# A change to a kernel

A Trainium2 kernel in raw Bass. Each change is traced through the code before it is run; then its result is given, and at the end why.

## The inputs

From the reference program:

~~~python
kernel_name = 'mk_gnn_resnorm_d4_gnn_r64_7ea764'
~~~

The reference program's inputs, by name, type and shape:

~~~text
x: float32 [50000, 96]
src: int32 [25000]
dst: int32 [25000]
edge_attr_17: float32 [25000, 17]
L0_gnn_W1: float32 [96, 17]
L0_gnn_b1: float32 [96]
L0_gnn_W2: float32 [96, 96]
L0_gnn_b2: float32 [96]
L0_gnn_Ws: float32 [96, 96]
L0_gnn_bs: float32 [96]
L0_gnn_Wn: float32 [96, 96]
L0_gnn_bn: float32 [96]
L3_gnn_W1: float32 [96, 96]
L3_gnn_b1: float32 [96]
L3_gnn_W2: float32 [96, 96]
L3_gnn_b2: float32 [96]
L3_gnn_prelu_a: float32 [96]
~~~

## The kernel

This version passes the check below. Parts that the changes do not touch are left out, as marked.

~~~python
from contextlib import ExitStack
import concourse.bass as bass
import numpy as np
from concourse import mybir
fp32 = mybir.dt.float32
bf16 = mybir.dt.bfloat16
i32 = mybir.dt.int32
ALU = mybir.AluOpType
ACT = mybir.ActivationFunctionType
AXX = mybir.AxisListType.X
N, E, D, ED = 50000, 25000, 96, 17
P = 128
EP = P - 1
U = 8
H = U // 2
NI = -(-(-(-E // EP)) // U)
NT = NI * U
UP = 10
CH = NT // 2
FULL = E // EP
REST = E - FULL * EP
PAD = 65000.0
BIG = 1 << 20
TROWS = P * NT
LO = 256
HP = 98
NODES = HP * 2 * LO
MAGIC = 12582912.0
MF = 8
F_IN, F_OUT, F_DEND, F_SSTART, F_L2, F_L1 = range(6)
R_KEY, R_COL, R_W, R_L1, R_TGT = range(5)
NP_ = 125
NJ = N // NP_
J = 8
NG = NJ // J
ZROWS = LO
# ... lines 37 to 40 left out
def hold(eng, sem, value, turns):
    eng.wait_ge(sem, value)
    eng.sem_inc(turns, 1)
class Signal:
    def __init__(self, sem, first):
        self.sem, self.at = sem, first
class Chain:
    def __init__(self, eng, sem):
        self.eng, self.sem, self.n = eng, sem, 0
# ... lines 50 to 53 left out
class Program:
    def __init__(self, nc, ctx, ins, out):
        self.nc, self.ctx, self.i, self.out = nc, ctx, ins, out
        self.turns = self.sem("turns_pool")
        self.turns_act = self.sem("turns_act")
        self.turns_dve = self.sem("turns_dve")
        self.turns_sp = self.sem("turns_sp")
# ... lines 61 to 63 left out
    def sem(self, name):
        return self.ctx.enter_context(self.nc.semaphore(name))
    def shared(self, name, dma=False, pool_dma=False):
        if name not in self.counters:
            self.counters[name] = Signal(self.sem(name), 0 if pool_dma else 16 if dma else 1)
            if not pool_dma:
                self.fresh.append(self.counters[name])
        return self.counters[name]
    def start(self, eng):
        for s in self.fresh:
            eng.sem_inc(s.sem, s.at)
        self.fresh = []
    def dram(self, name, shape, dt=fp32):
        return self.nc.dram_tensor(name, shape, dt).ap()
    def build(self):
        nc, ctx = self.nc, self.ctx
        def sb(name, shape, dt=fp32):
            return ctx.enter_context(nc.sbuf_tensor(name, shape, dt))
        self.bank = [ctx.enter_context(nc.psum_tensor(f"bank{b}", [P, 512], fp32)) for b in range(8)]
        self.ident = sb("ident", [P, P])
        self.src_i = sb("src_i", [P, NT], i32)
        self.dst_i = sb("dst_i", [P, NT], i32)
# ... lines 86 to 95 left out
        self.l1 = [sb(f"l1_{k}", [P, NT], i32) for k in range(2)]
# ... lines 97 to 99 left out
        self.brow_d = self.dram("brow_d", [NT, P])
        self.brow_s = self.dram("brow_s", [NT, P])
        self.srow = self.dram("srow", [NT, P])
        self.hrow = self.dram("hrow", [NT, P])
        self.meta = self.dram("meta", [NODES, MF])
        self.rec = self.dram("rec", [TROWS, MF])
        self.agg_d = self.dram("agg_d", [N, D])
        self.agg_s = self.dram("agg_s", [N, D])
        self.x1 = self.dram("x1", [N, D])
        self.tab1 = self.dram("tab1", [2 * TROWS + ZROWS, D])
        self.tab2 = self.dram("tab2", [2 * TROWS + N, D])
        self.xp = self.dram("xp", [P, NT * D])
        self.x3 = self.dram("x3", [N, D])
        self.z1 = self.dram("z1", [N, D])
# ... lines 114 to 151 stand in the diff
            self.passes("l3a", "plain", self.z1)
            self.dense("d3")
            self.passes("l3b", "plain", self.z2)
        self.dense("d4")
    def load_edges(self):
        nc, i = self.nc, self.i
        with ExitStack() as s:
            def tmp(name, shape, dt=fp32):
                return s.enter_context(nc.sbuf_tensor(name, shape, dt))
# ... lines 161 to 171 left out
            def _(pool):
                nc.gpsimd.memset(self.ident[:, :], 0.0).then_inc(identity, 1)
                pool.wait_ge(identity, 1)
                nc.gpsimd.affine_select(out=self.ident[:, :], in_=self.ident[:, :], compare_op=ALU.not_equal, fill=1.0,
                                        base=0, pattern=[[-1, P]], channel_multiplier=1).then_inc(identity, 1)
# ... lines 177 to 222 left out
            def _(pe):
                pe.wait_ge(identity, 2)
                pe.wait_ge(made, 1)
                for k in range(2):
                    for c in range(2):
                        nc.tensor.transpose(self.bank[2 * k + c][:, 0:CH], rowf[k][:, c, :],
                                            self.ident[0:CH, 0:CH]).then_inc(turned, 1)
# ... lines 230 to 232 left out
            def tmp(name, shape, dt=fp32):
                return s.enter_context(nc.sbuf_tensor(name, shape, dt))
# ... lines 235 to 261 left out
            def steps(eng, body):
                body(0, 0)
                with eng.Fori(0, (NI - 3) // 2) as k:
                    body(k * 2 + 1, 1)
                    body(k * 2 + 2, 0)
                body(NI - 2, 1)
                body(NI - 1, 0)
# ... lines 269 to 282 left out
                def body(n, b):
                    for u in range(U):
                        hold(pool, rounded.sem, rounded.at + n * U + (u + 1), self.turns)
                        if not (isinstance(n, int) and n * U + u < 2):
                            hold(pool, looked.sem, looked.at + n * U + (u - 1), self.turns)
                        nc.gpsimd.tensor_sub(fine[u % 2][:, :], snap[u % 2][:, :], coarse[u % 2][:, :]
                                             ).then_inc(split.sem, 1)
# ... lines 290 to 298 left out
                def body(n, b):
                    if not (isinstance(n, int) and n == 0):
                        sp.wait_ge(nears.sem, nears.at + n * U)
                        sp.sem_inc(self.turns_sp, 1)
                    if not (isinstance(n, int) and n == NI - 1):
                        load(n + 1, 1 - b)
# ... lines 305 to 424 left out
            def tmp(name, shape, dt=fp32):
                return s.enter_context(nc.sbuf_tensor(name, shape, dt))
# ... lines 427 to 450 left out
            def _(pe):
                for k in range(2):
                    pe.wait_ge(totals, k + 1)
                    nc.tensor.matmul(self.bank[2 + k][0:HP, 0:1], tri[:, :], cum[:, M - 1:M], start=True,
                                     stop=True).then_inc(offs, 1)
# ... lines 456 to 489 left out
            def _(sp):
                sp.wait_ge(made, 1)
                sp.dma_start(self.meta.rearrange("(p m) f -> p (m f)", p=HP),
                             record[:, :, :].rearrange("p m f -> p (m f)")).then_inc(stored, 16)
                sp.dma_start(self.dinv_n.rearrange("(p m) f -> p (m f)", p=HP), dinv[:, :]).then_inc(stored, 16)
                sp.wait_ge(stored, 32)
    def gather_rows(self, name, table, index, width, to, copy=None, clear=()):
# ... lines 497 to 537 left out
            def _(dve):
                if clear:
                    nc.vector.memset(zero[:, :], 0.0).then_inc(blank, 1)
                dve.sem_inc(moved.sem, 2)
                with dve.Fori(0, NI) as n:
                    for h in range(2):
                        for u in range(h * H, (h + 1) * H):
                            hold(dve, filled[u].sem, filled[u].at + n * 16 + 16, self.turns_dve)
                        nc.vector.tensor_copy(to[:, bass.ds((n * U + h * H) * width, H * width)],
                                              self.G[:, h * H * width:(h + 1) * H * width]).then_inc(moved.sem, 1)
            if copy is not None:
                @block.sync
                def _(sp):
                    sp.wait_ge(moved.sem, moved.at + 2 * NI + 2)
                    sp.dma_start(copy, to[:, :]).then_inc(stored.sem, 16)
                    sp.wait_ge(stored.sem, stored.at + 16)
        for u in range(U):
            filled[u].at += 16 * NI
        picked.at += 2 * NI
# ... lines 557 to 562 stand in the diff
            def tmp(name, shape, dt=fp32):
                return s.enter_context(nc.sbuf_tensor(name, shape, dt))
            valid, rank, a, b, c, edge = (tmp(n, [P, NT]) for n in ("valid", "rank", "wa", "wb", "wc", "edge"))
            record, blank = tmp("edge_record", [P, NT, MF]), tmp("blank_record", [P, NT, MF])
            row = tmp("record_row", [P, NT], i32)
            ring = tmp("record_ring", [P, U * MF])
            ms = self.ms[:, :].rearrange("p (t f) -> p t f", f=MF)
# ... lines 570 to 576 left out
            def _(act):
                act.wait_ge(roots, 1)
                for x in (a, b, c):
# ... lines 580 to 588 stand in the diff
                link = Chain(dve, chain)
                link(v.memset(blank[:, :, :], 0.0))
# ... lines 591 to 642 left out
                with dve.Fori(1, NI) as n:
                    for h in range(2):
                        hold(dve, sent[h].sem, sent[h].at + n * 16 * H, self.turns_dve)
# ... lines 646 to 652 stand in the diff
                with pool.Fori(0, NI) as n:
                    for h in range(2):
# ... lines 655 to 658 left out
                        for u in range(h * H, (h + 1) * H):
                            nc.gpsimd.indirect_dma_start(
                                out=self.rec, out_offset=bass.IndirectOffsetOnAxis(ap=self.cur[:, u:u + 1], axis=0),
                                in_=ring[:, u * MF:(u + 1) * MF], in_offset=None, bounds_check=TROWS - 1,
# ... lines 663 to 669 stand in the diff
                return s.enter_context(nc.sbuf_tensor(name, shape, dt))
            got = tmp("records", [P, NT, MF])
            step = tmp("record_step", [P, NT])
            rowb = tmp("rowb_s", [CH, 2, P])
            landed, keyed, turned, made, stored, chain = (self.sem(f"order_{n}") for n in
# ... lines 675 to 680 stand in the diff
                sp.wait_ge(made, 1)
                sp.dma_start(self.brow_s.rearrange("(c p) q -> p c q", c=2), rowb[:, :, :]).then_inc(stored, 16)
                sp.wait_ge(stored, 16)
            @block.vector
            def _(dve):
# ... lines 686 to 703 left out
                dve.sem_inc(made, 1)
            @block.tensor
            def _(pe):
                pe.wait_ge(keyed, 1)
# ... lines 708 to 820 stand in the diff
        tables = {"power": self.tab1, "smooth": self.tab2}.get(mode)
        table_at = N if mode == "smooth" else 0
        first = {"mul": self.i["x"], "plain": table, "power": self.x1,
# ... lines 824 to 834 left out
        landed = [self.shared(f"pass_landed{h}", True) for h in range(2)]
# ... lines 836 to 839 left out
        O, G = self.O, self.G
        U, H, NI = UP, UP // 2, NT // UP
        main, carry = self.bank[0:H], self.bank[H:H + 2]
        HD = H * D
# ... lines 844 to 852 left out
        def at_cols(start, size):
            return slice(start, start + size) if isinstance(start, int) else bass.ds(start, size)
        with ExitStack() as s:
            def tmp(n, shape, dt=fp32):
                return s.enter_context(nc.sbuf_tensor(f"{name}_{n}", shape, dt))
# ... lines 858 to 1095 left out
        gated.at += tiles * (mode == "mul")
        linked.at += 1 + 2 * smooth
        selfed.at += tiles * smooth
        for h in range(2):
            updated[h].at += K * NI * update
# ... lines 1101 to 1107 stand in the diff
        R4 = 4
        x2 = self.tab2[0:N, :]
        first = {"d0": i["x"], "d1": self.x1, "d2": x2, "d3": self.z1, "d4": self.z2}[kind]
        agg = self.agg_s if kind == "d1" else self.agg_d
        norm_to = {"d0": self.x1, "d1": x2, "d2": self.x3, "d4": self.out}.get(kind)
# ... lines 1113 to 1126 stand in the diff
        rows = lambda t: t.rearrange("(p j) d -> p (j d)", p=NP_)
        LMAX = 8
        def run(eng, parts):
            def turn(it, j):
# ... lines 1131 to 1142 left out
        with ExitStack() as s:
            def tmp(n, shape, dt=fp32):
                return s.enter_context(nc.sbuf_tensor(f"{kind}_{n}", shape, dt))
            X, A, Rr = tmp("X", [NP_, B * W]), tmp("A", [NP_, B * W]), tmp("R", [NP_, B * W])
            if normed:
                C, Q = tmp("C", [NP_, B * W]), tmp("Q", [NP_, B * W])
# ... lines 1149 to 1164 left out
            def v2(x, b):
                return x[:, b * W:(b + 1) * W]
            def v3(x, b):
                return v2(x, b).rearrange("p (j d) -> p j d", d=D)
# ... lines 1169 to 1172 left out
            def data(sg, g, b, m=1):
                return sg.at + (g - b) * (16 // B) * m + 16 * m
            def before(sg, g, b, m=1):
                return sg.at + (g - b) * (16 // B) * m
            if True:
                def load(g, b):
                    eng = nc.sync
                    hold(eng, read.sem, read.at + g + 1, self.turns_sp)
# ... lines 1181 to 1188 stand in the diff
                    cols = bass.ds(g * W, W) if not isinstance(g, int) else slice(g * W, (g + 1) * W)
                    eng.dma_start(rows(norm_to)[:, cols], v2(C, b)).then_inc(stored[b].sem, 16)
                def store_z(g, b):
                    eng = nc.sync
                    hold(eng, kept.sem, kept.at + g * 2 + 2 + 4, self.turns_sp)
                    cols = bass.ds(g * W, W) if not isinstance(g, int) else slice(g * W, (g + 1) * W)
# ... lines 1195 to 1197 left out
            def _(sp):
                n = 0
                with nc.allow_non_contiguous_dma(reason="weights are transposed once"):
# ... lines 1201 to 1213 left out
                    if conv:
                        weight(dinv[:, :], self.dinv_n[0:N, :].rearrange("(p j) a -> p (j a)", p=NP_))
                        weight(bias[:, :], i["c1" if kind == "d3" else "c2"].partition_broadcast(NP_))
# ... lines 1217 to 1224 stand in the diff
                for b in range(B):
                    groups = len(range(b, NG, B))
                    if normed:
                        sp.wait_ge(stored[b].sem, stored[b].at + 16 * groups)
                    if product_to is not None:
                        sp.wait_ge(zstored[b].sem, zstored[b].at + 16 * groups)
            mm_from = {"d0": 2, "d2": 7, "d3": 4}.get(kind)
            @block.tensor
            def _(pe):
# ... lines 1234 to 1238 left out
                def turn(g, b):
                    if kind == "d0":
                        pe.wait_ge(landed[b].sem, data(landed[b], g, b, 2))
                        sources = (X, A)
                    elif kind == "d2":
                        pe.wait_ge(divided.sem, divided.at + g + 1 + B)
                        sources = (C,)
                    else:
                        pe.wait_ge(active.sem, active.at + g + 1)
# ... lines 1248 to 1255 stand in the diff
                                                           src[:, c0:c0 + D], self.ident[0:NP_, 0:NP_])
                            last.then_inc(turned.sem, 1)
# ... lines 1258 to 1270 stand in the diff
                            if kind == "d0":
                                nc.tensor.matmul(o, xt[:, r:r + NP_], wa[:, :], start=True, stop=False)
                                last = nc.tensor.matmul(o, at_[:, r:r + NP_], wb[:, :], start=False, stop=True)
# ... lines 1274 to 1289 stand in the diff
                                                 ).then_inc(copied.sem, 1)
                            k += 1
                def square(g, b):
                    act.wait_ge(centred.sem, centred.at + g + 1 + B)
# ... lines 1294 to 1303 left out
                def keep(g, b):
                    b2 = b % 2
                    act.wait_ge(product.sem, product.at + g + 1 + 2)
                    act.wait_ge(zstored[b].sem, before(zstored[b], g, b))
                    for half in range(2):
# ... lines 1309 to 1319 stand in the diff
                    parts.append((mm_from, copy))
# ... lines 1321 to 1326 stand in the diff
                if kind == "d0":
                    nc.vector.memset(xt[D:D + 2, :], 1.0).then_inc(const.sem, 1)
                else:
                    dve.sem_inc(const.sem, 1)
                dve.sem_inc(read.sem, B)
                dve.sem_inc(spread.sem, B)
# ... lines 1333 to 1339 stand in the diff
                        done[0] += 1
                        ins.then_inc(inner.sem, 1)
                        dve.wait_ge(inner.sem, inner.at + g * steps + done[0])
# ... lines 1343 to 1355 left out
                    elif kind == "d1":
                        dve.wait_ge(scaled.sem, scaled.at + g + 1)
                        link(v.scalar_tensor_tensor(out=v2(Rr, b), in0=v2(X, b), scalar=1.0 + 0.1 / THETA,
                                                    in1=v2(A, b), op0=ALU.mult, op1=ALU.add))
                    elif kind == "d2":
# ... lines 1361 to 1383 stand in the diff
                def variance(g, b):
                    dve.wait_ge(squared.sem, squared.at + g + 1)
                    dve.wait_ge(rooted.sem, rooted.at + g + 1)
                    nc.vector.tensor_reduce(out=var[:, b * J:(b + 1) * J], in_=v3(Q, b), axis=AXX, op=ALU.add
                                            ).then_inc(spread.sem, 1)
                def invert(g, b):
# ... lines 1390 to 1408 stand in the diff
                        hold(pool, copied.sem, copied.at + g * 2 + 2, self.turns)
                    pool.wait_ge(summed.sem, summed.at + g + 1)
                    nc.gpsimd.tensor_tensor(out=v3(C, b), in0=v3(Rr, b), in1=per_row(mean, b), op=ALU.add
                                            ).then_inc(centred.sem, 1)
                def divide(g, b):
# ... lines 1414 to 1420 stand in the diff
        n_src = 2 if kind == "d0" else 1
# ... lines 1422 to 1428 stand in the diff
        copied.at += 2 * B + (2 * n_src * NG if mm_from is not None else 0)
        kept.at += 4 + 2 * NG * (product_to is not None)
# ... lines 1431 to 1433 left out
            sg.at += (NG + B) * normed
        if mm_from is not None:
# ... lines 1436 to 1446 stand in the diff
    ins = dict(x=x, src=src, dst=dst, ea=edge_attr_17, W1=W1, b1=b1, W2=W2, b2=b2, Ws=Ws, bs=bs, Wn=Wn, bn=bn,
               V1=V1, c1=c1, V2=V2, c2=c2, prelu_a=prelu_a)
# ... lines 1449 to 1453 left out
def kernel(**inputs):
# ... lines 1455 to 1460 left out
    for name in _INS:
        a = _np.ascontiguousarray(inputs[name])
        arrays[f"in_{name}_dram"] = a
        args.append(nc.dram_tensor(f"in_{name}_dram", a.shape, _mybir.dt.from_np(a.dtype), kind="ExternalInput").ap())
    for i, (shape, dtype) in enumerate(_OUTS):
        dt = _mybir.dt.from_np(_np.dtype(dtype))
        args.append(nc.dram_tensor(f"out_{i}_dram", shape, dt, kind="ExternalOutput").ap())
# ... lines 1468 to 1470 left out
~~~

## The check

Each version is built for the chip and then run in the instruction-level simulator with its race detector on. The run must end, and the outputs must be finite and agree with the reference within bounds. A version can fail by a data race, a semaphore race, a deadlock, NaN or inf, wrong values, a read of memory that it has not written, or a refusal by the build. The simulator fills memory that was never written with NaN and refuses most reads of bytes that still belong to an earlier tile. The race detector takes semaphore waits and drains, with what follows from them, as order. Queue order serves between TensorE's matmuls and transposes, except in the row-tile case below; on another engine it does not order a compute instruction's write after an earlier compute instruction's read, whatever the distance. It also counts as data races, when nothing orders them, two engines on one PSUM bank and 32-partition quadrant, reads included; two matmuls from different row tiles of one tiling mode into one bank and quadrant; and two Pool instructions in which different Q7 cores both read or both write the same 16 partitions, the cores being counted from each operand's start partition. A wait on an engine's compute instruction covers its earlier compute instructions. Most reads of SBUF or PSUM bytes last written under another tensor's name are refused, padding included.

## Change 1, to the kernel above

~~~diff
--- before.py
+++ after.py
@@ -114,38 +114,33 @@
         self.z2 = self.dram("z2", [N, D])
         self.dinv_n = self.dram("dinv_n", [NODES, 1])
         with ExitStack() as s:
-            def tmp(name, shape, dt=fp32):
-                return s.enter_context(nc.sbuf_tensor(name, shape, dt))
-            self.src_f = tmp("src_f", [P, NT])
-            self.load_edges()
-            self.cnt = tmp("cnt", [P, NT])
-            self.ms = tmp("ms", [P, NT * MF])
-            self.md = tmp("md", [P, NT * MF])
-            self.count_edges()
-            self.gather_rows("ms", self.meta, self.src_i, MF, self.ms, clear=(
-                (self.agg_d, NP_), (self.agg_s, NP_), (self.tab1[2 * TROWS:2 * TROWS + ZROWS, :], P)))
-            self.gather_rows("md", self.meta, self.dst_i, MF, self.md, clear=(
-                (self.tab1[TROWS:2 * TROWS, :], P), (self.tab2[N:N + 2 * TROWS, :], P)))
-            self.edge_records()
-        self.load_records()
+            self.T = s.enter_context(nc.sbuf_tensor("T0", [P, NT * D], fp32))
+            with ExitStack() as s2:
+                def tmp(name, shape, dt=fp32):
+                    return s2.enter_context(nc.sbuf_tensor(name, shape, dt))
+                self.src_f = tmp("src_f", [P, NT])
+                self.load_edges()
+                self.cnt = tmp("cnt", [P, NT])
+                self.ms = tmp("ms", [P, NT * MF])
+                self.md = tmp("md", [P, NT * MF])
+                self.count_edges()
+                self.gather_rows("ms", self.meta, self.src_i, MF, self.ms, clear=(
+                    (self.agg_d, NP_), (self.agg_s, NP_), (self.tab1[2 * TROWS:2 * TROWS + ZROWS, :], P)))
+                self.gather_rows("md", self.meta, self.dst_i, MF, self.md, clear=(
+                    (self.tab1[TROWS:2 * TROWS, :], P), (self.tab2[N:N + 2 * TROWS, :], P)))
+                self.edge_records()
+            self.rows = s.enter_context(nc.sbuf_tensor("rows_l0", [P, NT * P], fp32))
+            self.load_records(self.brow_d)
+            self.passes("l0", "mul")
         with ExitStack() as s:
-            self.rows = s.enter_context(nc.sbuf_tensor("rows_l0", [P, NT * P], fp32))
-            self.T = s.enter_context(nc.sbuf_tensor("T0", [P, NT * D], fp32))
-            self.load_keys(self.brow_d)
-            self.edge_mlp()
-            self.passes("l0", "mul")
-        self.dense("d0")
-        with ExitStack() as s:
-            self.rows = s.enter_context(nc.sbuf_tensor("rows_l1", [P, NT * P], fp32))
-            self.T = s.enter_context(nc.sbuf_tensor("T1", [P, NT * D], fp32))
-            self.load_keys(self.brow_s)
-            self.passes("l1", "power")
-        self.dense("d1")
-        with ExitStack() as s:
-            self.rows = s.enter_context(nc.sbuf_tensor("rows_l2", [P, NT * P], fp32))
+            self.rows = s.enter_context(nc.sbuf_tensor("rows", [P, NT * P], fp32))
+            self.dense("d0", self.brow_s)
+            with ExitStack() as s2:
+                self.T = s2.enter_context(nc.sbuf_tensor("T1", [P, NT * D], fp32))
+                self.passes("l1", "power")
+            self.dense("d1", self.brow_d)
             with ExitStack() as s2:
                 self.T = s2.enter_context(nc.sbuf_tensor("T2", [P, NT * D], fp32))
-                self.load_keys(self.brow_d)
                 self.gather_rows("t2", self.tab2, self.dst_i, D, self.T, self.xp)
                 self.passes("l2", "smooth")
             self.dense("d2")
@@ -557,6 +552,99 @@
         moved.at += 2 * NI + 2
         stored.at += 16 * (copy is not None)
         cleared.at += 16 * clears
+    def edge_mlp(self, s, block):
+        nc, i = self.nc, self.i
+        def tmp(name, shape, dt=fp32):
+            return s.enter_context(nc.sbuf_tensor(name, shape, dt))
+        def at_cols(start, size):
+            return slice(start, start + size) if isinstance(start, int) else bass.ds(start, size)
+        C = ED + 1
+        w1 = tmp("w1a", [C, D])
+        w2 = tmp("w2a", [D + 1, D])
+        ea = tmp("ea", [P, 2, U * C])
+        eat = tmp("eat", [C, U * P])
+        hid = tmp("hid", [D + 1, U * P])
+        weights, blank, in0, in1 = (self.sem(f"mlp_{n}") for n in ("weights", "blank", "in0", "in1"))
+        turned, copied, hidden, rect, product, kept = (
+            self.shared(f"mlp_{n}") for n in ("turned", "copied", "hidden", "rect", "product", "kept"))
+        landed = (in0, in1)
+        of = i["ea"]
+        def steps(eng, body):
+            with eng.Fori(0, NI // 2) as k:
+                body(k * 2, 0)
+                body(k * 2 + 1, 1)
+            body(NI - 1, 0)
+        @block.sync
+        def _(sp):
+            with nc.allow_non_contiguous_dma(reason="weights are transposed once"):
+                sp.dma_start(w1[0:ED, :], i["W1"].rearrange("c k -> k c")).then_inc(weights, 16)
+                sp.dma_start(w1[ED:C, :], i["b1"].rearrange("(a c) -> a c", a=1)).then_inc(weights, 16)
+                sp.dma_start(w2[0:D, :], i["W2"].rearrange("c k -> k c")).then_inc(weights, 16)
+                sp.dma_start(w2[D:D + 1, :], i["b2"].rearrange("(a c) -> a c", a=1)).then_inc(weights, 16)
+                sp.wait_ge(blank, 2)
+                def body(n, b):
+                    v = ea[:, b, :].rearrange("p (t c) -> p t c", c=C)
+                    sp.wait_ge(turned.sem, turned.at + n * 2 + 2)
+                    if isinstance(n, int):
+                        first = n * U * EP
+                        full = (E - first) // EP
+                        sp.dma_start(v[1:P, 0:full, 0:ED], of[first:first + full * EP, :].rearrange(
+                            "(t q) c -> q t c", q=EP)).then_inc(landed[b], 16)
+                        sp.dma_start(v[1:REST + 1, full:full + 1, 0:ED], of[first + full * EP:E, :].rearrange(
+                            "(t q) c -> q t c", t=1)).then_inc(landed[b], 16)
+                    else:
+                        sp.dma_start(v[1:P, :, 0:ED], of[bass.ds(n * (U * EP), U * EP), :].rearrange(
+                            "(t q) c -> q t c", q=EP)).then_inc(landed[b], 16)
+                steps(sp, body)
+        @block.vector
+        def _(dve):
+            for b in range(2):
+                nc.vector.memset(ea[:, b, :], 1.0).then_inc(blank, 1)
+            nc.vector.memset(hid[D:D + 1, :], 1.0).then_inc(blank, 1)
+        @block.tensor
+        def _(pe):
+            pe.sem_inc(turned.sem, 4)
+            pe.wait_ge(weights, 64)
+            pe.wait_ge(blank, 3)
+            def body(n, b):
+                pe.wait_ge(landed[b], 16 * (n // 2 + 2) if isinstance(n, int) else (n - b) * 8 + 16)
+                for k in range(2):
+                    pe.wait_ge(copied.sem, copied.at + n * 2)
+                    for u in range(k * H, (k + 1) * H):
+                        last = nc.tensor.transpose(self.bank[k][0:C, (u - k * H) * P:(u - k * H + 1) * P],
+                                                   ea[:, b, u * C:(u + 1) * C], self.ident[:, :])
+                    last.then_inc(turned.sem, 1)
+                for k in range(2):
+                    pe.wait_ge(copied.sem, copied.at + n * 2 + k + 1)
+                    pe.wait_ge(rect.sem, rect.at + n * 2)
+                    nc.tensor.matmul(self.bank[2 + k][0:D, :], w1[:, :], eat[:, k * H * P:(k + 1) * H * P],
+                                     start=True, stop=True).then_inc(hidden.sem, 1)
+                for k in range(2):
+                    pe.wait_ge(rect.sem, rect.at + n * 2 + k + 1)
+                    pe.wait_ge(kept.sem, kept.at + n * 2)
+                    for u in range(k * H, (k + 1) * H):
+                        last = nc.tensor.matmul(self.bank[4 + k][:, (u - k * H) * D:(u - k * H + 1) * D],
+                                                hid[:, u * P:(u + 1) * P], w2[:, :], start=True, stop=True)
+                    last.then_inc(product.sem, 1)
+            steps(pe, body)
+        @block.scalar
+        def _(act):
+            def body(n, b):
+                for k in range(2):
+                    act.wait_ge(turned.sem, turned.at + n * 2 + k + 5)
+                    act.wait_ge(hidden.sem, hidden.at + n * 2)
+                    nc.scalar.activation(eat[:, k * H * P:(k + 1) * H * P], self.bank[k][0:C, :],
+                                         ACT.Copy).then_inc(copied.sem, 1)
+                for k in range(2):
+                    act.wait_ge(hidden.sem, hidden.at + n * 2 + k + 1)
+                    act.wait_ge(product.sem, product.at + n * 2)
+                    nc.scalar.activation(hid[0:D, k * H * P:(k + 1) * H * P], self.bank[2 + k][0:D, :],
+                                         ACT.Relu).then_inc(rect.sem, 1)
+                for k in range(2):
+                    hold(act, product.sem, product.at + n * 2 + k + 1, self.turns_act)
+                    nc.scalar.activation(self.T[:, at_cols((n * U + k * H) * D, H * D)],
+                                         self.bank[4 + k][:, 0:H * D], ACT.Copy).then_inc(kept.sem, 1)
+            steps(act, body)
     def edge_records(self):
         nc = self.nc
         with ExitStack() as s:
@@ -580,9 +668,11 @@
                     nc.scalar.activation(x[:, :], x[:, :], ACT.Sqrt).then_inc(rooted, 1)
             @block.sync
             def _(sp):
+                self.start(sp)
                 sp.wait_ge(blanked, 1)
                 sp.dma_start(self.rec.rearrange("(p t) f -> p (t f)", p=P),
                              blank[:, :, :].rearrange("p t f -> p (t f)")).then_inc(stored, 16)
+            self.edge_mlp(s, block)
             @block.vector
             def _(dve):
                 v = nc.vector
@@ -646,7 +736,6 @@
                         fill_ring(n, h)
             @block.gpsimd
             def _(pool):
-                self.start(pool)
                 nc.gpsimd.iota(edge[:, :], pattern=[[EP, NT]], base=-1, channel_multiplier=1,
                                allow_small_or_imprecise_dtypes=True).then_inc(const, 1)
                 pool.wait_ge(stored, 16)
@@ -663,7 +752,7 @@
                                 oob_is_err=False).then_inc(sent[h].sem, 16)
                 for h in range(2):
                     pool.wait_ge(sent[h].sem, sent[h].at + 16 * H * NI)
-    def load_records(self):
+    def load_records(self, brow):
         nc = self.nc
         with ExitStack() as s:
             def tmp(name, shape, dt=fp32):
@@ -675,6 +764,11 @@
                                                           ("landed", "keyed", "turned", "made", "stored", "chain"))
             tiles = bass.AP(self.rec.tensor, 0, [[MF, P], [EP * MF, NT], [1, MF]])
             block = s.enter_context(nc.Block())
+            @block.scalar
+            def _(act):
+                keys_there = self.load_keys(act, brow)
+                self.start(act)
+                act.wait_ge(*keys_there)
             @block.sync
             def _(sp):
                 sp.dma_start(got[:, :, :], tiles).then_inc(landed, 16)
@@ -708,113 +802,12 @@
                 for c in range(2):
                     nc.tensor.transpose(self.bank[c][0:CH, 0:P], self.key_s[:, c * CH:(c + 1) * CH],
                                         self.ident[:, :]).then_inc(turned, 1)
-    def load_keys(self, brow):
-        nc = self.nc
-        landed = self.shared("keys_landed", True)
-        with nc.Block() as block:
-            @block.sync
-            def _(sp):
-                self.start(sp)
-                sp.dma_start(self.rows[:, :], brow.rearrange("t q -> (t q)").partition_broadcast(P)
-                             ).then_inc(landed.sem, 16)
-                sp.wait_ge(landed.sem, landed.at + 16)
-        landed.at += 16
-    def edge_mlp(self):
-        nc, i = self.nc, self.i
-        with ExitStack() as s:
-            def tmp(name, shape, dt=fp32):
-                return s.enter_context(nc.sbuf_tensor(name, shape, dt))
-            C = ED + 1
-            w1 = tmp("w1a", [C, D])
-            w2 = tmp("w2a", [D + 1, D])
-            ea = tmp("ea", [P, 2, U * C])
-            eat = tmp("eat", [C, U * P])
-            hid = tmp("hid", [D + 1, U * P])
-            weights, blank, in0, in1 = (self.sem(f"mlp_{n}") for n in ("weights", "blank", "in0", "in1"))
-            turned, copied, hidden, rect, product, kept = (
-                self.shared(f"mlp_{n}") for n in ("turned", "copied", "hidden", "rect", "product", "kept"))
-            landed = (in0, in1)
-            of = i["ea"]
-            block = s.enter_context(nc.Block())
-            def steps(eng, body):
-                with eng.Fori(0, NI // 2) as k:
-                    body(k * 2, 0)
-                    body(k * 2 + 1, 1)
-                body(NI - 1, 0)
-            @block.sync
-            def _(sp):
-                self.start(sp)
-                with nc.allow_non_contiguous_dma(reason="weights are transposed once"):
-                    sp.dma_start(w1[0:ED, :], i["W1"].rearrange("c k -> k c")).then_inc(weights, 16)
-                    sp.dma_start(w1[ED:C, :], i["b1"].rearrange("(a c) -> a c", a=1)).then_inc(weights, 16)
-                    sp.dma_start(w2[0:D, :], i["W2"].rearrange("c k -> k c")).then_inc(weights, 16)
-                    sp.dma_start(w2[D:D + 1, :], i["b2"].rearrange("(a c) -> a c", a=1)).then_inc(weights, 16)
-                    sp.wait_ge(blank, 2)
-                    def body(n, b):
-                        v = ea[:, b, :].rearrange("p (t c) -> p t c", c=C)
-                        sp.wait_ge(turned.sem, turned.at + n * 2 + 2)
-                        if isinstance(n, int):
-                            first = n * U * EP
-                            full = (E - first) // EP
-                            sp.dma_start(v[1:P, 0:full, 0:ED], of[first:first + full * EP, :].rearrange(
-                                "(t q) c -> q t c", q=EP)).then_inc(landed[b], 16)
-                            sp.dma_start(v[1:REST + 1, full:full + 1, 0:ED], of[first + full * EP:E, :].rearrange(
-                                "(t q) c -> q t c", t=1)).then_inc(landed[b], 16)
-                        else:
-                            sp.dma_start(v[1:P, :, 0:ED], of[bass.ds(n * (U * EP), U * EP), :].rearrange(
-                                "(t q) c -> q t c", q=EP)).then_inc(landed[b], 16)
-                    steps(sp, body)
-            @block.vector
-            def _(dve):
-                for b in range(2):
-                    nc.vector.memset(ea[:, b, :], 1.0).then_inc(blank, 1)
-                nc.vector.memset(hid[D:D + 1, :], 1.0).then_inc(blank, 1)
-                def body(n, b):
-                    for k in range(2):
-                        dve.wait_ge(product.sem, product.at + n * 2 + k + 1)
-                        nc.vector.tensor_copy(self.T[:, bass.ds((n * U + k * H) * D, H * D)],
-                                              self.bank[4 + k][:, 0:H * D]).then_inc(kept.sem, 1)
-                steps(dve, body)
-            @block.tensor
-            def _(pe):
-                pe.sem_inc(turned.sem, 4)
-                pe.wait_ge(weights, 64)
-                pe.wait_ge(blank, 3)
-                def body(n, b):
-                    pe.wait_ge(landed[b], 16 * (n // 2 + 2) if isinstance(n, int) else (n - b) * 8 + 16)
-                    for k in range(2):
-                        pe.wait_ge(copied.sem, copied.at + n * 2)
-                        for u in range(k * H, (k + 1) * H):
-                            last = nc.tensor.transpose(self.bank[k][0:C, (u - k * H) * P:(u - k * H + 1) * P],
-                                                       ea[:, b, u * C:(u + 1) * C], self.ident[:, :])
-                        last.then_inc(turned.sem, 1)
-                    for k in range(2):
-                        pe.wait_ge(copied.sem, copied.at + n * 2 + k + 1)
-                        pe.wait_ge(rect.sem, rect.at + n * 2)
-                        nc.tensor.matmul(self.bank[2 + k][0:D, :], w1[:, :], eat[:, k * H * P:(k + 1) * H * P],
-                                         start=True, stop=True).then_inc(hidden.sem, 1)
-                    for k in range(2):
-                        pe.wait_ge(rect.sem, rect.at + n * 2 + k + 1)
-                        pe.wait_ge(kept.sem, kept.at + n * 2)
-                        for u in range(k * H, (k + 1) * H):
-                            last = nc.tensor.matmul(self.bank[4 + k][:, (u - k * H) * D:(u - k * H + 1) * D],
-                                                    hid[:, u * P:(u + 1) * P], w2[:, :], start=True, stop=True)
-                        last.then_inc(product.sem, 1)
-                steps(pe, body)
-            @block.scalar
-            def _(act):
-                def body(n, b):
-                    for k in range(2):
-                        act.wait_ge(turned.sem, turned.at + n * 2 + k + 5)
-                        act.wait_ge(hidden.sem, hidden.at + n * 2)
-                        nc.scalar.activation(eat[:, k * H * P:(k + 1) * H * P], self.bank[k][0:C, :],
-                                             ACT.Copy).then_inc(copied.sem, 1)
-                    for k in range(2):
-                        act.wait_ge(hidden.sem, hidden.at + n * 2 + k + 1)
-                        act.wait_ge(product.sem, product.at + n * 2)
-                        nc.scalar.activation(hid[0:D, k * H * P:(k + 1) * H * P], self.bank[2 + k][0:D, :],
-                                             ACT.Relu).then_inc(rect.sem, 1)
-                steps(act, body)
+    def load_keys(self, eng, brow):
+        keys = self.shared("keys_landed", True)
+        eng.dma_start(self.rows[:, :], brow.rearrange("t q -> (t q)").partition_broadcast(P)
+                      ).then_inc(keys.sem, 16)
+        keys.at += 16
+        return keys.sem, keys.at
     def passes(self, name, mode, table=None):
         nc = self.nc
         K = {"mul": 1, "plain": 1, "power": K1, "smooth": K2}[mode]
@@ -1101,7 +1094,7 @@
             stored[h].at += (K - 1) * 16 * NI
             sent[h].at += 16 * H * NI
             landed[h].at += K * NI * 16 * (mode == "smooth")
-    def dense(self, kind):
+    def dense(self, kind, brow=None):
         nc, i = self.nc, self.i
         W = J * D
         B = 4
@@ -1113,14 +1106,16 @@
         product_to = {"d2": self.z1, "d3": self.z2}.get(kind)
         normed = norm_to is not None
         conv = kind in ("d3", "d4")
-        loads = 3 if kind == "d4" else 2
+        loads = 2
         names = ("read", "turned", "copied", "product", "summed", "centred", "squared", "spread", "rooted", "inverted", "divided",
-                 "shifted", "scaled", "active", "kept", "inner")
+                 "shifted", "scaled", "active", "kept", "inner", "averaged", "added", "totalled")
         sig = {n: self.shared(f"dense_{n}") for n in names}
-        read, turned, copied, product, summed, centred, squared, spread, rooted, inverted, divided, shifted, scaled, active, kept, inner = (
+        read, turned, copied, product, summed, centred, squared, spread, rooted, inverted, divided, shifted, scaled, active, kept, inner, averaged, added, totalled = (
             sig[n] for n in names)
         landed = [self.shared(f"dense_landed{b}", True) for b in range(B)]
         stored = [self.shared(f"dense_stored{b}", True) for b in range(B)]
+        x3_there = [self.shared(f"dense_x3_{b}", True) for b in range(B)]
+        late = 2 if kind == "d4" else 0
         zstored = [self.shared(f"dense_zstored{b}", True) for b in range(B)]
         wts = self.shared("dense_weights", True)
         const = self.shared("dense_const")
@@ -1181,8 +1176,10 @@
                     cols = bass.ds(g * W, W) if not isinstance(g, int) else slice(g * W, (g + 1) * W)
                     eng.dma_start(v2(X, b), rows(first)[:, cols]).then_inc(landed[b].sem, 16)
                     eng.dma_start(v2(A, b), rows(agg)[:, cols]).then_inc(landed[b].sem, 16)
-                    if kind == "d4":
-                        eng.dma_start(v2(X3, b), rows(self.x3)[:, cols]).then_inc(landed[b].sem, 16)
+                def load_x3(g, b):
+                    hold(nc.sync, added.sem, added.at + g + 1, self.turns_sp)
+                    cols = bass.ds(g * W, W) if not isinstance(g, int) else slice(g * W, (g + 1) * W)
+                    nc.sync.dma_start(v2(X3, b), rows(self.x3)[:, cols]).then_inc(x3_there[b].sem, 16)
                 def store(g, b):
                     eng = nc.sync
                     hold(eng, divided.sem, divided.at + g + 1 + B, self.turns_sp)
@@ -1217,8 +1214,10 @@
                         weight(slope[:, :], i["prelu_a"].partition_broadcast(NP_))
                 assert n == n_w
                 parts = [(0, load)]
+                if kind == "d4":
+                    parts.append((1, load_x3))
                 if normed:
-                    parts.append((6, store))
+                    parts.append((6 + late, store))
                 if product_to is not None:
                     parts.append((8 if kind == "d2" else 5, store_z))
                 run(sp, parts)
@@ -1248,8 +1247,8 @@
                         sources = (Rr,)
                     pe.wait_ge(copied.sem, copied.at + g * 2 * len(sources) + 2 * B)
                     k = 0
-                    for src in sources:
-                        for half in range(2):
+                    for half in range(2):
+                        for src in sources:
                             for j in range(R4):
                                 c0 = b * W + (half * R4 + j) * D
                                 last = nc.tensor.transpose(self.bank[k][0:D, j * NP_:(j + 1) * NP_],
@@ -1258,13 +1257,13 @@
                             k += 1
                 def mult(g, b):
                     n_src = 2 if kind == "d0" else 1
-                    pe.wait_ge(copied.sem, copied.at + g * 2 * n_src + 2 * n_src + 2 * B)
                     if kind == "d0":
                         pe.wait_ge(read.sem, read.at + g + B - 1)
                     else:
                         pe.wait_ge(kept.sem, kept.at + g * 2 + 2)
                     b2 = b % 2
                     for half in range(2):
+                        pe.wait_ge(copied.sem, copied.at + (g * 2 + half + 1) * n_src + 2 * B)
                         for j in range(R4):
                             r = (b2 * J + half * R4 + j) * NP_
                             o = self.bank[4 + b2 * 2 + half][0:NP_, j * D:(j + 1) * D]
@@ -1274,16 +1273,18 @@
                             else:
                                 last = nc.tensor.matmul(o, xt[:, r:r + NP_], wa[:, :], start=True, stop=True)
                     last.then_inc(product.sem, 1)
-                run(pe, [(mm_from + 1, mult), (mm_from, turn)])
+                run(pe, [(mm_from, turn), (mm_from, mult)])
             @block.scalar
             def _(act):
+                if brow is not None:
+                    keys_there = self.load_keys(act, brow)
                 def copy(g, b):
                     b2 = b % 2
                     act.wait_ge(product.sem, product.at + g + 1)
                     k = 0
                     n_src = 2 if kind == "d0" else 1
-                    for to in ((xt, at_) if kind == "d0" else (xt,)):
-                        for half in range(2):
+                    for half in range(2):
+                        for to in ((xt, at_) if kind == "d0" else (xt,)):
                             act.wait_ge(turned.sem, turned.at + g * 2 * n_src + k + 1)
                             c0 = (b2 * J + half * R4) * NP_
                             nc.scalar.activation(to[0:D, c0:c0 + R4 * NP_], self.bank[k][0:D, 0:R4 * NP_], ACT.Copy
@@ -1309,11 +1310,22 @@
                         c0 = b * W + half * R4 * D
                         nc.scalar.activation(Z[:, c0:c0 + R4 * D], self.bank[4 + b2 * 2 + half][0:NP_, 0:R4 * D],
                                              ACT.Copy).then_inc(kept.sem, 1)
+                def average(g, b):
+                    hold(act, landed[b].sem, data(landed[b], g, b, loads), self.turns_act)
+                    for j in range(J):
+                        c0 = b * W + j * D
+                        col = bass.ds(g * J + j, 1) if not isinstance(g, int) else slice(g * J + j, g * J + j + 1)
+                        last = nc.scalar.activation(X[:, c0:c0 + D], X[:, c0:c0 + D], ACT.Copy, scale=dinv[:, col])
+                    last.then_inc(averaged.sem, 1)
+                if kind == "d4":
+                    act.wait_ge(wts.sem, wts.at + 16 * n_w)
                 act.wait_ge(const.sem, const.at + 2)
                 act.sem_inc(copied.sem, 2 * B)
                 act.sem_inc(kept.sem, 4)
                 act.sem_inc(rooted.sem, B)
-                parts = [(5, root), (4, square)] if normed else []
+                parts = [(5 + late, root), (4 + late, square)] if normed else []
+                if kind == "d4":
+                    parts.append((2, average))
                 if product_to is not None:
                     parts.append((mm_from + 1, keep))
                 if mm_from is not None:
@@ -1321,6 +1333,8 @@
                 if kind == "d1":
                     parts.append((2, scale_agg))
                 run(act, parts)
+                if brow is not None:
+                    act.wait_ge(*keys_there)
             @block.vector
             def _(dve):
                 nc.vector.memset(eps[:, :], 1e-5).then_inc(const.sem, 1)
@@ -1333,7 +1347,7 @@
                 dve.sem_inc(inverted.sem, B)
                 if conv:
                     dve.wait_ge(wts.sem, wts.at + 16 * n_w)
-                steps = {"d0": 3, "d1": 2, "d2": 2, "d3": 3, "d4": 6}[kind]
+                steps = {"d0": 3, "d1": 2, "d2": 2, "d3": 2, "d4": 2}[kind]
                 def residual(g, b):
                     done = [0]
                     def link(ins):
@@ -1361,23 +1375,27 @@
                         link(v.scalar_tensor_tensor(out=v2(Rr, b), in0=v2(X, b), scalar=2.0, in1=v2(A, b),
                                                     op0=ALU.mult, op1=ALU.add))
                     else:
-                        cols = bass.ds(g * J, J) if not isinstance(g, int) else slice(g * J, (g + 1) * J)
-                        link(v.tensor_tensor(out=v3(Rr, b), in0=v3(X, b),
-                                             in1=dinv[:, cols].unsqueeze(2).to_broadcast([NP_, J, D]), op=ALU.mult))
                         dve.wait_ge(shifted.sem, shifted.at + g + 1)
-                        link(v.tensor_add(v2(Rr, b), v2(Rr, b), v2(A, b)))
+                        dve.wait_ge(averaged.sem, averaged.at + g + 1)
+                        link(v.tensor_add(v2(Rr, b), v2(X, b), v2(A, b)))
                         link(v.scalar_tensor_tensor(out=v3(A, b), in0=v3(Rr, b), scalar=0.0, in1=per_feature(slope),
                                                     op0=ALU.min, op1=ALU.mult))
                         last = v.scalar_tensor_tensor(out=v2(Rr, b), in0=v2(Rr, b), scalar=0.0, in1=v2(A, b),
                                                       op0=ALU.max, op1=ALU.add)
-                        if kind == "d3":
-                            last.then_inc(active.sem, 1)
-                            dve.wait_ge(active.sem, active.at + g + 1)
-                            dve.sem_inc(read.sem, 1)
-                            return
-                        link(last)
-                        link(v.tensor_add(v2(Rr, b), v2(Rr, b), v2(X3, b)))
+                        last.then_inc(active.sem, 1)
+                        dve.wait_ge(active.sem, active.at + g + 1)
+                        dve.sem_inc(read.sem, 1)
+                        return
                     dve.sem_inc(read.sem, 1)
+                    average_of(g, b, link)
+                def x3_added(g, b):
+                    def link(ins):
+                        ins.then_inc(totalled.sem, 1)
+                        dve.wait_ge(totalled.sem, totalled.at + g + 1)
+                    dve.wait_ge(added.sem, added.at + g + 1 + B)
+                    average_of(g, b, link)
+                def average_of(g, b, link):
+                    v = nc.vector
                     link(v.tensor_reduce(out=mean[:, b * J:(b + 1) * J], in_=v3(Rr, b), axis=AXX, op=ALU.add))
                     v.tensor_single_scalar(mean[:, b * J:(b + 1) * J], mean[:, b * J:(b + 1) * J], -1.0 / D,
                                            op=ALU.mult).then_inc(summed.sem, 1)
@@ -1390,19 +1408,35 @@
                     dve.wait_ge(rooted.sem, rooted.at + g + 1 + B)
                     dve.wait_ge(divided.sem, divided.at + g + 1)
                     nc.vector.reciprocal(inv[:, b * J:(b + 1) * J], std[:, b * J:(b + 1) * J]).then_inc(inverted.sem, 1)
-                run(dve, ([(6, invert), (5, variance)] if normed else []) + [(3, residual)])
+                parts = [(6 + late, invert), (5 + late, variance)] if normed else []
+                if kind == "d4":
+                    parts.append((5, x3_added))
+                run(dve, parts + [(3, residual)])
             @block.gpsimd
             def _(pool):
                 self.start(pool)
                 if normed:
                     pool.sem_inc(centred.sem, B)
                     pool.sem_inc(divided.sem, B)
+                if kind == "d4":
+                    pool.sem_inc(added.sem, B)
                 if conv:
                     pool.wait_ge(wts.sem, wts.at + 16 * n_w)
                 def shift(g, b):
                     pool.wait_ge(landed[b].sem, data(landed[b], g, b, loads))
                     nc.gpsimd.tensor_tensor(out=v3(A, b), in0=v3(A, b), in1=per_feature(bias), op=ALU.add
                                             ).then_inc(shifted.sem, 1)
+                def average(g, b):
+                    hold(pool, landed[b].sem, data(landed[b], g, b, loads), self.turns)
+                    cols = bass.ds(g * J, J) if not isinstance(g, int) else slice(g * J, (g + 1) * J)
+                    nc.gpsimd.tensor_tensor(out=v3(X, b), in0=v3(X, b),
+                                            in1=dinv[:, cols].unsqueeze(2).to_broadcast([NP_, J, D]), op=ALU.mult
+                                            ).then_inc(averaged.sem, 1)
+                def add_x3(g, b):
+                    pool.wait_ge(active.sem, active.at + g + 1)
+                    hold(pool, x3_there[b].sem, data(x3_there[b], g, b), self.turns)
+                    nc.gpsimd.tensor_tensor(out=v2(Rr, b), in0=v2(Rr, b), in1=v2(X3, b), op=ALU.add
+                                            ).then_inc(added.sem, 1)
                 def centre(g, b):
                     hold(pool, stored[b].sem, before(stored[b], g, b), self.turns)
                     if kind == "d2":
@@ -1414,7 +1448,11 @@
                     pool.wait_ge(inverted.sem, inverted.at + g + 1 + B)
                     nc.gpsimd.tensor_tensor(out=v3(C, b), in0=v3(C, b), in1=per_row(inv, b), op=ALU.mult
                                             ).then_inc(divided.sem, 1)
-                parts = [(6, divide), (4, centre)] if normed else []
+                parts = [(6 + late, divide), (4 + late, centre)] if normed else []
+                if kind == "d4":
+                    parts.append((4, add_x3))
+                if kind == "d3":
+                    parts.append((2, average))
                 if conv:
                     parts.append((2, shift))
                 run(pool, parts)
@@ -1422,7 +1460,8 @@
         read.at += NG + B
         const.at += 2
         wts.at += 16 * n_w
-        inner.at += NG * {"d0": 3, "d1": 2, "d2": 2, "d3": 3, "d4": 6}[kind]
+        inner.at += NG * {"d0": 3, "d1": 2, "d2": 2, "d3": 2, "d4": 2}[kind]
+        totalled.at += NG * (kind == "d4")
         spread.at += B + NG * normed
         rooted.at += B + NG * normed
         inverted.at += B + NG * normed
@@ -1436,11 +1475,14 @@
             turned.at += 2 * n_src * NG
             product.at += NG + 2
         shifted.at += NG * conv
-        active.at += NG * (kind == "d3")
+        active.at += NG * conv
+        averaged.at += NG * conv
+        added.at += (NG + B) * (kind == "d4")
         scaled.at += NG * (kind == "d1")
         for b in range(B):
             groups = 16 * len(range(b, NG, B))
             landed[b].at += groups * loads
+            x3_there[b].at += groups * (kind == "d4")
             stored[b].at += groups * normed
             zstored[b].at += groups * (product_to is not None)
 def build_program(nc, x, src, dst, edge_attr_17, W1, b1, W2, b2, Ws, bs, Wn, bn, V1, c1, V2, c2, prelu_a, out):
~~~

### Trace

1. The hunks, in order.
 - build: `T0` is allocated before load_edges. `rows_l0` comes after edge_records, and `load_records(self.brow_d)` replaces load_keys and edge_mlp. One `rows` tensor serves d0 to d3. `dense("d0", self.brow_s)` and `dense("d1", self.brow_d)` prefetch keys.
 - edge_mlp now takes `(s, block)` and joins edge_records' block. It has no `self.start(sp)`. The copy of banks 4 and 5 into T moves from Vector to Scalar.
 - edge_records: `self.start` moves from the Pool body to the top of the sync body, ahead of `self.edge_mlp(s, block)`.
 - load_records: a Scalar body runs load_keys, start and a wait.
 - load_keys: issues the DMA, adds 16 to `keys.at`, returns the pair.
 - dense: new signals averaged, added, totalled and x3_there; `loads` is 2; half-major order in turn, copy and mult; PE parts reordered; d3 and d4 stages reworked; counter updates.

2. Space. NI = 25 and NT = 200. T takes 76800 B per partition and rows 102400 B, together 179200 B. load_records adds got 6400, step 800 and rowb 1024. The passing l0 already held T and rows together. d0 under rows has five 12288 B buffers plus xt and at_ of 8000 B each. The passing d2 sat under rows with Z in place of at_. The full total cannot be formed from the printed lines, but nothing printed exceeds a passing neighbour.

3. The edge_mlp signals. Who gives them their first value? `turned, copied, hidden, rect, product, kept` come from `self.shared(f"mlp_{n}")`, each with `at` = 1. shared only appends to `self.fresh`; the increment is made by `start`, which runs `eng.sem_inc(s.sem, s.at)` over that list and then empties it. The old edge_mlp called shared and then `self.start(sp)` in its own sync body. The new one has no start.

4. The remaining start in edge_records is the first line of its sync body, which is written before `self.edge_mlp(s, block)`. With bodies traced as they are decorated, fresh at that moment holds none of the mlp signals, which do not exist yet. The Pool body, written last and formerly the place of start, no longer calls it. The six signals therefore stay in fresh until the next start, in load_records, which is a later block.

5. Run the first trip. PE: `pe.sem_inc(turned.sem, 4)` gives turned = 4. weights reaches 64 from four DMAs and blank reaches 3. For landed[0], n = k*2 with k = 0 and b = 0 gives 16, which the first load supplies: sync waits turned >= 1 + 0 + 2 = 3 and has 4. Then `pe.wait_ge(copied.sem, copied.at + n * 2)` asks copied >= 1.

6. Who raises copied? Only Scalar's `.then_inc(copied.sem, 1)`, after `act.wait_ge(turned.sem, turned.at + n * 2 + k + 5)`, which is turned >= 6 at k = 0. Turned is 4 and rises only with PE's transposes. Scalar also asks hidden >= 1 with hidden at 0. PE waits on Scalar and Scalar on PE. With the start increments present, copied = 1 opens PE and turned = 1 + 4 + 1 = 6 opens Scalar; hidden, product, rect and kept open likewise.

7. Could start(act) in load_records release it? It belongs to the next block, after edge_records' bodies, and the Scalar queue is itself stuck in the mlp body. Scalar's queue does not reach that sem_inc. The one doubt is whether a Block calls its bodies at decoration or at its exit. At exit, the sync body would see the mlp signals in fresh and this suspicion would close. The lines do not settle that.

8. load_records, under either reading. load_keys creates keys_landed with `at` = 16, issues the DMA with +16, and sets `keys.at` to 32. Then `self.start(act)` increments by the present `s.at`, 32 rather than 16. `act.wait_ge(*keys_there)` asks 32, and the sem_inc alone supplies it. The DMA's 16 are not needed, and the final value is 48 against a count of 32. The Trainium skill's DMA page says that only the full completion increment means all data landed, so the wait orders nothing. In d0 the wait asks 48, already present before its DMA. This is a second fault: a semaphore wait that does not stand for the load, and a data race on rows in l0.

9. The Scalar copy to T. `kept` is raised by Scalar and PE waits `kept.at + n * 2` before overwriting banks 4 and 5. ScalarE may read PSUM and write SBUF. at_cols gives a static slice for n = 24: columns 18432 up to 19200, within T. The order closes once the first values exist.

10. dense half-major order, d0. turn fills banks k = 0..3 as (half 0 X, half 0 A, half 1 X, half 1 A). copy reads in the same order with `k + 1`. mult at half 0 asks copied.at + g*4 + 2 + 8, both half-0 copies; at half 1, +4. PE parts (mm_from, turn) then (mm_from, mult) run turn first, and copy for g waits product.at + g + 1, from an offset of 2 in the counter. This closes.

11. d4. add_x3 waits active and x3_there; load_x3 waits added.at + g + 1, with added preset to B = 4 by Pool, so a slot's reuse follows the add of g - 4. x3_added waits added.at + g + 1 + 4. averaged and active advance by NG for d3 and d4, added by NG + 4, totalled by NG. Scalar waits on the weights before dinv in d4, and Pool waits in d3. Nothing fails in these.

12. Weighing. The unmet first values in edge_mlp stop PE and Scalar on every schedule and are met earliest, in edge_records. The oversized preset in load_records comes after it and would show as a data race on rows in l0 if bodies were traced only at block exit. The forecast is a hang on copied, with the data race as the alternative.

Verdict before the run: it deadlocks (chance of passing: 5 in 100).

### Result

The version deadlocked.

~~~text
DeadlockException: Deadlock detected!
simulate(): machine quiescent with 21 timeline(s) still parked — deadlock:
  Core 0: PE waits for ACT, ACT waits for PE.
  The program has branches, so an instruction said to be still to come may never run.
  Core 0: PE is stuck at I-2828 (Matmult, kernel.py:614): mlp_copied (Sem163) is 0 and must be >= 1. ACT I-2946 (Activation, kernel.py:636) would add 1, but comes 1 instruction after I-2944, where ACT is stuck; 6 more instructions woul
~~~

## Trying a fix

Steps 3 to 6 found it: PE I-2828 sees mlp_copied (Sem163) at 0, needing 1; ACT is stuck at I-2944. The cut message hides ACT's wait. The mlp signals need a start after creation. Step 8's 32-for-16 preset of keys_landed is the same misplaced start, mended too.

~~~diff
--- before.py
+++ after.py
@@ -577,4 +577,5 @@
         @block.sync
         def _(sp):
+            self.start(sp)
             with nc.allow_non_contiguous_dma(reason="weights are transposed once"):
                 sp.dma_start(w1[0:ED, :], i["W1"].rearrange("c k -> k c")).then_inc(weights, 16)
@@ -767,6 +768,7 @@
             @block.scalar
             def _(act):
+                self.shared("keys_landed", True)
+                self.start(act)
                 keys_there = self.load_keys(act, brow)
-                self.start(act)
                 act.wait_ge(*keys_there)
             @block.sync
~~~

The start in edge_mlp's sync body gives all six signals their 1 before the weight loads, so copied >= 1 opens PE and turned reaches 6 for Scalar. keys_landed gets 16 before its DMA, so the wait for 32 needs that DMA, and d0 asks 48 after the next. No space is added. The main risk is a fault in the reordered dense or in left-out passes lines that the deadlock hid. Chance of passing: 76 in 100.

The patched version passed the check.

The run confirms that the patched version ends with right outputs; it was not run on a chip. Both hunks cure: each preset now precedes what relies on it. The keys_landed hunk was not tested alone, and no run showed its fault by itself. The start kept in edge_records is left in place. The change keeps its merged block and its key prefetch, and no other printed place needs mending.

## Why change 1 failed

The rule, read from `shared` and `start`: the first value of a signal not made with `pool_dma` is right, and there in time, only if `start` is traced after `shared` has made the signal and before `at` advances, and its `sem_inc` stands where its queue can reach it without a wait that needs that value. The `start` in load_records comes after the mlp signals are made, but stands behind the Scalar waits that need them. Before the change, edge_mlp called `self.start(sp)` in its own sync body after its `shared` calls, and load_keys called it before its DMA and before `landed.at += 16`; that protected both places. The repair restores both orders. A chip would hang too: the Trainium skill's page on debugging hangs lists unsatisfiable semaphore waits as a cause (not run).

The trace in hindsight. Steps 3 to 6 decided it, and they hold. Step 7's open doubt is settled: the printed 0 fits a sync body traced at decoration, before the mlp signals existed. Step 10 rested on the left-out lines of `run`. Step 8's second fault was not reached by the failing run. The patched version does not have it: `self.shared("keys_landed", True)` and `self.start(act)` come before load_keys, so 16 is preset and the wait for 32 needs the DMA.

To carry over. When a helper that creates lazily initialised signals is moved into another function's block, check that the call that gives their first values is still traced after they are created and before `at` advances, and that its increments do not stand behind a wait that needs them.
